# Gated delta-rule attention layer with FIR branches and channel-mix feed-forward

A Trainium2 kernel in raw Bass, and a series of changes to it. Each change is traced through the code, then its result is given.

The kernel first runs once per batch row (`B` = 4). It normalises the tokens, turns them with TensorE transposes, projects, convolves and activates the values, and keeps windows and gates for later. It then walks `N` = 16 chunks of `C` = 64 tokens. Each chunk gets q and k projections, a triangular inverse built in `NL` = 5 levels, a delta-rule state update held in `bank[7]`, a gated output, a residual and a channel-mix feed-forward block. The sync queue moves data, Pool builds several of the block-diagonal copies and the powers, Scalar applies activations and empties PSUM, Vector does elementwise work, and TensorE multiplies and transposes. Order between engines comes from hand-placed semaphores whose thresholds count per batch row or per chunk, and engines also wait on their own earlier work.

## The inputs

The reference program's inputs, by name, type and shape:

~~~text
L0_attn_hidden_states: float32 [4, 1024, 256]
L0_attn_Wq: float32 [256, 256]
L0_attn_Wk: float32 [256, 256]
L0_attn_Wv: float32 [256, 256]
L0_attn_Wb: float32 [4, 256]
L0_attn_conv_q: float32 [256, 4]
L0_attn_conv_k: float32 [256, 4]
L0_attn_conv_v: float32 [256, 4]
L0_attn_fir_s: float32 [4, 64, 3]
L0_attn_fir_m: float32 [4, 64, 15]
L0_attn_fir_l: float32 [4, 64, 63]
L0_attn_gate_w: float32 [4, 5, 256]
L0_attn_gate_b: float32 [4, 5]
L0_attn_log_temp: float32 [4, 1]
L0_attn_eps_param: float32 [4, 1]
L0_attn_norm_w: float32 [64]
L0_attn_Wo: float32 [256, 256]
L0_ffn_W_r: float32 [256, 256]
L0_ffn_W_k: float32 [256, 256]
L0_ffn_W_v: float32 [256, 256]
L0_ffn_mu_r: float32 [256]
L0_ffn_mu_k: float32 [256]
~~~

## The kernel

This version passes the check below. Parts that the changes do not touch are left out, as marked.

~~~python
from contextlib import ExitStack
import concourse.bass as bass
from concourse import mybir
F32 = mybir.dt.float32
ALU = mybir.AluOpType
ACT = mybir.ActivationFunctionType
AX = mybir.AxisListType.X
P = 128
B, L, D, H = 4, 1024, 256, 4
DK = D // H
C = 64
N = L // C
HALVES = D // P
PAIRS = H // 2
U = PAIRS * B
G4 = B
BLK = B * N
TAPS = 4
PAD = TAPS - 1
LP = L + PAD
NG = 6
LTAPS, MTAPS = 64, 16
LEVELS = (2, 4, 8, 16, 32)
NL = len(LEVELS)
GC = 64
FG = D // GC
EPS, L2EPS = 1e-5, 1e-6
G_SHIFTED, G_STEPS = 5, 11
C_ID, C_R, C_LOW, C_UP, C_NM1, C_LV, C_HS = 0, 128, 192, 256, 320, 384, 384 + 64 * NL
NCONST = C_HS + 2
NSMALL = 3 * HALVES * TAPS + 2 * HALVES + 1 + PAIRS * 5 + 2 * PAIRS
def build(nc, x, out, wgate, consts, smalls, wq, wk, wv, wo, wr, wfk, wfv, fl, fms):
    ctx = ExitStack()
    with ctx:
        def sb(name, shape):
            return ctx.enter_context(nc.sbuf_tensor(name, shape, F32))
        def sem(name):
            return ctx.enter_context(nc.semaphore(name))
        xnT_dram = nc.dram_tensor("xnT_scratch", (P, HALVES, B, LP), F32, kind="Internal").ap()
        v_dram = nc.dram_tensor("v_scratch", (N, P, U, DK), F32, kind="Internal").ap()
# ... lines 41 to 47 left out
        def level_mask(l):
            return cst[:, C_LV + C * l:C_LV + C * (l + 1)]
# ... lines 50 to 63 left out
        A_V = BLK * D
        A_T = 3 * C * GC
# ... lines 66 to 69 left out
        def carve(whole, at, *shape):
            n = 1
            for k in shape:
                n *= k
            view = whole[:, at[0]:at[0] + n]
            at[0] += n
            if len(shape) == 2:
                return view.rearrange("p (a b) -> p a b", b=shape[1])
            if len(shape) == 3:
                return view.rearrange("p (a b c) -> p a b c", b=shape[1], c=shape[2])
            return view
        M_TILES = L // P
        SA = 2 * M_TILES * D + HALVES * LP + HALVES * (C + L) + N * PAIRS * DK
# ... lines 83 to 99 left out
        def take(*shape):
            return carve(arena, ac, *shape)
# ... lines 102 to 111 left out
        bank = [ctx.enter_context(nc.psum_tensor(f"bank{i}", [P, 512], F32)) for i in range(8)]
# ... lines 113 to 128 left out
        HH = [slice(0, 64), slice(64, 128)]
        N_W = 7 + 1 + 1
        def alone(eng):
            eng.nop(nofuse=True)
        def grp(g):
            return slice(G4 * g, G4 * g + G4)
        def units(ap, k=C):
            return ap.rearrange("p (u k) -> p u k", k=k)
        @block.sync
        def _(sp):
# ... lines 139 to 141 left out
            for key, src in (("v", wv), ("q", wq), ("k", wk), ("o", wo), ("r", wr), ("fk", wfk), ("fv", wfv)):
                sp.dma_start(w[key][:, :, :], src.rearrange("(h p) d -> p h d", p=P)).then_inc(s["weights_in"], 16)
            sp.dma_start(w_gate[:, :, :], wgate.rearrange("(h p) d -> p h d", p=P)).then_inc(s["weights_in"], 16)
            sp.dma_start(small[:, :], smalls).then_inc(s["weights_in"], 16)
            def bands(g):
                for t in range(C):
                    sp.dma_start(toep_l[t + 1:t + 1 + LTAPS, t, :], fl[:, bass.ds(g * GC, GC)]).then_inc(s["toep_l_in"], 16)
            def bands_ms(g):
                for t in range(C):
                    sp.dma_start(toep_ms[t + 49:t + 49 + MTAPS, :, t, :], fms[:, :, bass.ds(g * GC, GC)]).then_inc(s["toep_ms_in"], 16)
# ... lines 152 to 156 left out
            def xT_store(b):
                sp.wait_ge(s["a_xT_out"], b * 4 + 4)
                alone(sp)
                sp.dma_start(xnT_dram[:, :, b, :], xnT).then_inc(s["a_xT_stored"], 16)
            def v_store(b):
                sp.wait_ge(s["a_vb"], b * 16 + 16)
                alone(sp)
                for pr in range(PAIRS):
                    sp.dma_start(v_dst[:, pr, b], vb[:, :, pr, :]).then_inc(s["a_vb_stored"], 16)
            with sp.Fori(0, B - 1) as b:
                xT_store(b)
                sp.wait_ge(s["a_normed"], b * 8 + 8)
                alone(sp)
                sp.dma_start(xa, x_flat[:, b + 1]).then_inc(s["xa_in"], 16)
# ... lines 171 to 180 left out
            def chunk_in(n):
                sp.wait_ge(s["proj"], n * 4)
                alone(sp)
                for hf in range(HALVES):
                    sp.dma_start(xwin[:, hf], xnT_dram[:, hf, :, bass.ds(n * C, C + PAD)]).then_inc(s["window_in"], 16)
                sp.wait_ge(s["vp"], n * 1)
                alone(sp)
                sp.wait_ge(s["ov"], n * 2)
                alone(sp)
                sp.dma_start(v_c, v_dram[n]).then_inc(s["v_in"], 16)
            def rows_in(n):
                sp.wait_ge(s["x1"], n * 1)
                alone(sp)
                for bb in range(2):
                    for j in range(2):
                        sp.dma_start(x_in[HH[bb], j, :], x4[2 * j + bb, n]).then_inc(s["x_in"], 16)
            def rows_out(n):
                sp.wait_ge(s["y_out"], n * 1 + 1)
                alone(sp)
                for bb in range(2):
                    for j in range(2):
                        sp.dma_start(out4[2 * j + bb, n], y_out[HH[bb], j, :]).then_inc(s["stored"], 16)
            sp.wait_ge(s["fir_mm"], 12 * FG)
            sp.wait_ge(s["a_xT_stored"], 16 * B)
# ... lines 205 to 214 left out
        def _(pool):
# ... lines 216 to 220 left out
            with pool.Fori(0, B) as b:
                pool.wait_ge(s["a_stats"], b * 3 + 3)
                pool.tensor_tensor(rs_a[:, :], ve_a[:, :], neg_half[:, 0:M_TILES], ALU.pow).then_inc(s["a_rs"], 1)
            pool.wait_ge(s["a_win"], 8 * B)
            pool.wait_ge(s["a_gate"], B)
            pool.wait_ge(s["a_xT_stored"], 16 * B)
# ... lines 227 to 244 left out
            pool.wait_ge(s["state_zero"], 1)
            def two(n, sem_name, dst, src, g):
                alone(pool)
                for hh in range(2):
                    pool.tensor_copy(dst[HH[hh], grp(g), HH[hh]], src[HH[hh], grp(g), :]).then_inc(s[sem_name], 1)
            def bd_qk(n):
                for t in range(4):
                    kind, g = t // 2, t % 2
                    pool.wait_ge(s["silu"], n * 4 + t + 1)
                    if kind == 0:
                        pool.wait_ge(s["gram"], n * 2)
                    else:
                        pool.wait_ge(s["omm"], n * 1)
                    two(n, "bd", (kT_bd, qT_bd)[kind], kq[:, :, kind, :], g)
                pool.wait_ge(s["bd"], n * 8 + 8)
            def scalars(n):
                pool.wait_ge(s["sumsq_out"], n * 2 + 2)
                pool.wait_ge(s["scal"], n * 4)
                pool.wait_ge(s["vp"], n * 1)
                pool.tensor_tensor(rk, ssel, neg_half[:, :].rearrange("p (a b) -> p a b", b=U), ALU.pow).then_inc(s["scal"], 1)
                pool.wait_ge(s["scal"], n * 4 + 1)
                beta = gates[:, 5, :, :].rearrange("p r (b n) -> p (r b) n", n=N)[:, :, bass.ds(n, 1)]
                p3 = gates[:, 3, :, :].rearrange("p r (b n) -> p (r b) n", n=N)[:, :, bass.ds(n, 1)]
                rr = rk.rearrange("p a (u o) -> p a u o", o=1)
                one = lambda t: t.rearrange("p a (u o) -> p (a u) o", o=1)
                pool.tensor_tensor(one(bv), beta, rr[:, 0], ALU.mult).then_inc(s["scal"], 1)
                pool.wait_ge(s["o1"], n * 1)
                pool.tensor_tensor(one(qs), p3, rr[:, 1], ALU.mult).then_inc(s["scal"], 1)
                pool.wait_ge(s["scal"], n * 4 + 2)
                pool.wait_ge(s["zs"], n * 2)
                pool.tensor_tensor(d2, bv, rk[:, 0:1], ALU.mult).then_inc(s["scal"], 1)
            def values(n):
                pool.wait_ge(s["v_in"], n * 16 + 16)
                pool.wait_ge(s["umm"], n * 1)
                pool.tensor_tensor(vp, v_c, bv.rearrange("p a (u o) -> p (a u) o", o=1).broadcast_to((P, U, DK)),
                                   ALU.mult).then_inc(s["vp"], 1)
            def direct(n):
                p4 = gates[:, 4, :, :].rearrange("p r (b n) -> p (r b) n", n=N)[:, :, bass.ds(n, 1)]
                local = fir[:, :, :, :].rearrange("p d r (b n) -> p (r b) d n", n=N)[:, :, :, bass.ds(n, 1)]
                pool.wait_ge(s["o2"], n * 1)
                pool.tensor_tensor(ov, v_c, p4.broadcast_to((P, U, DK)), ALU.mult).then_inc(s["ov"], 1)
                pool.wait_ge(s["ov"], n * 2 + 1)
                ov4 = ov.rearrange("p u (d o) -> p u d o", o=1)
                pool.tensor_tensor(ov4, ov4, local, ALU.add).then_inc(s["ov"], 1)
            def bd_m(n):
                for g in range(2):
                    pool.wait_ge(s["mc"], n * 2 + g + 1)
                    two(n, "mbd", M_bd, Mc, g)
                for g in range(2):
                    pool.wait_ge(s["x2"], n * 4 + 2 * g + 2)
                    two(n, "xbd0", X_bd, X2, g)
                pool.wait_ge(s["xbd0"], n * 4 + 4)
            def bd_z(n):
                pool.wait_ge(s["umm"], n * 1)
                for g in range(2):
                    pool.wait_ge(s["z"], n * 12 + 10 + g + 1)
                    two(n, "zbd", Z_bd, Z, g)
                pool.wait_ge(s["zbd"], n * 4 + 4)
            def power(n, src_sem, per, dst_sem, dst, src, k):
                pool.wait_ge(s[src_sem], n * per + per)
                pool.tensor_tensor(dst, src, neg_half[:, 0:k].rearrange("p (a b) -> p a b", a=1) if k == U
                                   else neg_half[:, 0:k], ALU.pow).then_inc(s[dst_sem], 1)
            def halo(n):
                pool.wait_ge(s["mix"], n * 4)
                pool.wait_ge(s["xf"], n * 2)
                alone(pool)
                pool.tensor_copy(xf[:, :, :, 0:1], xf[:, :, :, C:C + 1]).then_inc(s["halo"], 1)
            def first(n):
                bd_qk(n)
                scalars(n)
                pool.wait_ge(s["scal"], n * 4 + 4)
                bd_m(n)
                values(n)
                direct(n)
                pool.wait_ge(s["ov"], n * 2 + 2)
                bd_z(n)
            first(0)
            with pool.Fori(0, N - 1) as n:
                bd_qk(n + 1)
                power(n, "oms", 2, "ro", ro, oms, U)
                scalars(n + 1)
                pool.wait_ge(s["scal"], n * 4 + 8)
                bd_m(n + 1)
                values(n + 1)
                direct(n + 1)
                power(n, "st1", 3, "r1", rs[:, 0], ve[:, 0], 2)
                halo(n)
                power(n, "st2", 3, "r2", rs[:, 1], ve[:, 1], 2)
                power(n, "st3", 3, "r3", rs[:, 2], ve[:, 2], 2)
                pool.wait_ge(s["r3"], n * 1 + 1)
                bd_z(n + 1)
            n = N - 1
            power(n, "oms", 2, "ro", ro, oms, U)
            power(n, "st1", 3, "r1", rs[:, 0], ve[:, 0], 2)
            halo(n)
            power(n, "st2", 3, "r2", rs[:, 1], ve[:, 1], 2)
            power(n, "st3", 3, "r3", rs[:, 2], ve[:, 2], 2)
        @block.scalar
        def _(act):
            act.wait_ge(s["weights_in"], 16 * N_W)
            act.wait_ge(s["pads_set"], 2)
            def a_xT_out(b, q):
                act.wait_ge(s["a_xT"], b * 4 + q + 1)
                if q == 0:
                    act.wait_ge(s["a_proj"], b * 8)
                    act.wait_ge(s["a_gate"], b * 1)
                    act.wait_ge(s["a_xT_stored"], b * 16)
                act.activation(xnT[:, :, PAD + 256 * q:PAD + 256 * q + 256],
                               bank[q % 2][:, :].rearrange("p (h t) -> p h t", h=HALVES), ACT.Copy).then_inc(s["a_xT_out"], 1)
            def a_tap(b, i):
                act.wait_ge(s["a_proj"], b * 8 + i + 1)
                act.wait_ge(s["a_vT"], b * 8 + (i - 1 if i >= 2 else 0))
                act.activation(cva[:, i % 2, :], bank[2 + i % 2][:, PAD:PAD + 256], ACT.Copy,
                               scale=conv_w[:, 2, i % 2, PAD:PAD + 1]).then_inc(s["a_tap"], 1)
            def a_silu(b, i):
                act.wait_ge(s["a_conv"], b * 24 + 3 * i + 3)
                act.wait_ge(s["a_win"], b * 8)
                act.activation(vT[:, i % 2, C + 256 * (i // 2):C + 256 * (i // 2) + 256], cva[:, i % 2, :],
                               ACT.Silu).then_inc(s["a_vT"], 1)
            def a_win_out(b, i):
                act.wait_ge(s["a_vb"], b * 16 + 2 * i + 2)
                act.activation(vwin[:, P * (i % 2):P * (i % 2) + P, bass.ds(b * N + 4 * (i // 2), 4)],
                               bank[4 + i % 2][:, :].rearrange("p (k c) -> p c k", k=4), ACT.Copy).then_inc(s["a_win_out"], 1)
            with act.Fori(0, B) as b:
                a_xT_out(b, 0)
                a_xT_out(b, 1)
                for q in range(4):
                    a_tap(b, 2 * q)
                    a_tap(b, 2 * q + 1)
                    if q < 2:
                        a_xT_out(b, q + 2)
                    a_silu(b, 2 * q)
                    a_silu(b, 2 * q + 1)
                    if q >= 1:
                        a_win_out(b, 2 * q - 2)
                        a_win_out(b, 2 * q - 1)
                a_win_out(b, 6)
                a_win_out(b, 7)
            act.activation(inv_temp[:, :], inv_temp[:, :], ACT.Exp, scale=-1.0).then_inc(s["g_exp"], 1)
            act.wait_ge(s["a_gate_out"], 8 * B)
            act.activation(gates[:, 5], gates[:, 5], ACT.Tanh, scale=0.5).then_inc(s["g_exp"], 1)
            act.wait_ge(s["g_step"], G_SHIFTED)
            act.activation(gates[:, 0:5], gates[:, 0:5], ACT.Exp).then_inc(s["g_exp"], 1)
            act.wait_ge(s["fir_mm"], 12 * FG)
            act.wait_ge(s["bd_zero"], 1)
            def tap(n, t):
                act.wait_ge(s["proj"], n * 4 + t + 1)
                act.wait_ge(s["silu"], n * 4)
                act.activation(cv[:, t], bank[t % 2][:, 0:B * (C + PAD)].rearrange("p (b t) -> p b t", b=B)[:, :, PAD:],
                               ACT.Copy, scale=conv_w[:, 1 - t // 2, t % 2, PAD:PAD + 1]).then_inc(s["tap"], 1)
            def silu(n, t):
                kind, g = t // 2, t % 2
                act.wait_ge(s["conv"], n * 12 + 3 * t + 3)
                act.wait_ge(s["gram"], n * 2)
                act.wait_ge(s["bd"], n * 8)
                act.wait_ge(s["square"], n * 4)
                act.activation(kq[:, grp(g), kind, :], cv[:, t], ACT.Silu).then_inc(s["silu"], 1)
            def square(n, t):
                kind, g = t // 2, t % 2
                act.wait_ge(s["silu"], n * 4 + t + 1)
                act.wait_ge(s["sumsq"], n * 1)
                for twice in range(2):
                    last = act.activation(sq[:, U * kind + G4 * g:U * kind + G4 * g + G4, twice, :], kq[:, grp(g), kind, :],
                                          ACT.Square)
                last.then_inc(s["square"], 1)
            def kbd_out(n):
                act.wait_ge(s["state"], n * 1)
                for g in range(2):
                    act.wait_ge(s["ktr"], n * 2 + g + 1)
                    act.activation(k_bd[:, grp(g), :], units(bank[g][:, :], P), ACT.Copy).then_inc(s["kbd"], 1)
            def wbd_out(n):
                act.wait_ge(s["umm"], n * 1)
                for g in range(2):
                    act.wait_ge(s["wmm"], n * 2 + g + 1)
                    for hh in range(2):
                        act.activation(wT_bd[HH[hh], grp(g), HH[hh]], units(bank[2 + g][HH[hh], 0:256]), ACT.Copy,
                                       scale=-1.0).then_inc(s["wbd"], 1)
            def u_out(n):
                act.wait_ge(s["umm"], n * 1 + 1)
                act.activation(ut, units(bank[4][:, :]), ACT.Copy).then_inc(s["ut"], 1)
            def state_out(n):
                act.wait_ge(s["state"], n * 1 + 1)
                act.wait_ge(s["omm"], n * 1 + 1)
                act.activation(S, units(bank[7][:, :]), ACT.Copy).then_inc(s["S"], 1)
            def o_square(n):
                act.wait_ge(s["o2"], n * 1 + 1)
                act.activation(osq, o2, ACT.Square).then_inc(s["osq"], 1)
            def oT_out(n):
                act.wait_ge(s["oT_mm"], n * 1 + 1)
                act.activation(oT, units(bank[4][:, :]), ACT.Copy, scale=norm_w[:, 0:1]).then_inc(s["oT"], 1)
            def xf_out(n):
                act.wait_ge(s["xT"], n * 1 + 1)
                act.wait_ge(s["halo"], n * 1 + 1)
                for hf in range(HALVES):
                    act.activation(xf[:, hf, :, 1:], bank[4][:, 256 * hf:256 * hf + 256].rearrange("p (b t) -> p b t", b=B),
                                   ACT.Copy).then_inc(s["xf"], 1)
            def ffn_act(n):
                act.wait_ge(s["kmm"], n * 1 + 1)
                act.wait_ge(s["ka"], n * 1)
                act.activation(rl, bank[5][:, :].rearrange("p (h t) -> p h t", h=2), ACT.Relu).then_inc(s["rl"], 1)
                act.wait_ge(s["rl"], n * 1 + 1)
                act.activation(ka, rl, ACT.Square).then_inc(s["ka"], 1)
                act.wait_ge(s["rmm"], n * 1 + 1)
                act.activation(th, bank[6][:, :].rearrange("p (j c) -> p j c", j=2), ACT.Tanh, scale=0.5).then_inc(s["th"], 1)
            def qk(n, kind):
                for g in range(2):
                    tap(n, 2 * kind + g)
                for g in range(2):
                    silu(n, 2 * kind + g)
                for g in range(2):
                    square(n, 2 * kind + g)
            qk(0, 0)
            qk(0, 1)
# ... lines 458 to 482 left out
        @block.vector
        def _(dve):
            dve.wait_ge(s["weights_in"], 16 * N_W)
            dve.wait_ge(s["consts_in"], 16)
            def a_norm(b):
                dve.wait_ge(s["xa_in"], b * 16 + 16)
                dve.wait_ge(s["a_normed"], b * 8)
                for m in range(M_TILES):
                    last = nc.vector.bn_stats(stats_a[:, m, :], xa[:, m, :])
                last.then_inc(s["a_stats"], 1)
                dve.wait_ge(s["a_stats"], b * 3 + 1)
                alone(dve)
                for m in range(M_TILES):
                    last = nc.vector.bn_aggr(mv_a[:, m, :], stats_a[:, m, :])
                last.then_inc(s["a_stats"], 1)
                dve.wait_ge(s["a_stats"], b * 3 + 2)
                nc.vector.tensor_scalar(ve_a[:, :].rearrange("p (m o) -> p m o", o=1), mv_a[:, :, 1:2], EPS, None,
                                        ALU.add).then_inc(s["a_stats"], 1)
                dve.wait_ge(s["a_rs"], b * 1 + 1)
                dve.wait_ge(s["a_xT"], b * 4)
                for m in range(M_TILES):
                    nc.vector.tensor_scalar(xna[:, m, :], xa[:, m, :], mv_a[:, m, 0:1], rs_a[:, m:m + 1],
                                            ALU.subtract, ALU.mult).then_inc(s["a_normed"], 1)
            def a_conv(b, i):
                for j in range(PAD):
                    if j == 0:
                        dve.wait_ge(s["a_tap"], b * 8 + i + 1)
                    else:
                        dve.wait_ge(s["a_conv"], b * 24 + 3 * i + j)
                    nc.vector.scalar_tensor_tensor(cva[:, i % 2, :], bank[2 + i % 2][:, j:j + 256],
                                                   conv_w[:, 2, i % 2, j:j + 1], cva[:, i % 2, :],
                                                   ALU.mult, ALU.add).then_inc(s["a_conv"], 1)
            def a_vb(b, i):
                q, pr = i // 2, i % 2
                dve.wait_ge(s["a_win"], b * 8 + i + 1)
                dve.wait_ge(s["a_vb_stored"], b * 32)
                for hh in range(2):
                    nc.vector.tensor_copy(vb[HH[hh], 4 * q:4 * q + 4, pr, :],
                                          units(bank[4 + pr][64:128, :], P)[:, :, HH[hh]]).then_inc(s["a_vb"], 1)
            def a_gates(b):
                dve.wait_ge(s["a_gate"], b * 1 + 1)
                dst = gates.rearrange("p g r (b m two) -> p b g r m two", b=B, two=2)
                for par in range(2):
                    src = bank[6][HH[par], 0:M_TILES * H * NG].rearrange("p (m h g) -> p h g m", h=H, g=NG)
                    for hh in range(2):
                        for pr in range(PAIRS):
                            nc.vector.tensor_copy(dst[HH[hh], b, :, pr, :, par], src[:, 2 * pr + hh]).then_inc(s["a_gate_out"], 1)
            with dve.Fori(0, B) as b:
                a_norm(b)
# ... lines 532 to 541 left out
            def then(ins):
                steps[0] += 1
                ins.then_inc(s["g_step"], 1)
                dve.wait_ge(s["g_step"], steps[0])
# ... lines 546 to 589 left out
            def over(ap, u=G4):
                return ap.rearrange("p (o k) -> p o k", o=1).broadcast_to((ap.shape[0], u, C))
            def per_row(ap, g=None):
                v = ap.rearrange("p a (u o) -> p (a u) o", o=1)
                return v.broadcast_to((P, U, C)) if g is None else v[:, grp(g)].broadcast_to((P, G4, C))
            def conv(n, t):
                ps = bank[t % 2][:, 0:B * (C + PAD)].rearrange("p (b t) -> p b t", b=B)
                for j in range(PAD):
                    if j == 0:
                        dve.wait_ge(s["tap"], n * 4 + t + 1)
                    else:
                        dve.wait_ge(s["conv"], n * 12 + 3 * t + j)
                    nc.vector.scalar_tensor_tensor(cv[:, t], ps[:, :, j:j + C], conv_w[:, 1 - t // 2, t % 2, j:j + 1],
                                                   cv[:, t], ALU.mult, ALU.add).then_inc(s["conv"], 1)
            def sumsq_out(n):
                dve.wait_ge(s["sumsq"], n * 1 + 1)
                src = bank[2][:, 0:4 * U].rearrange("p (a u h) -> p a u h", a=2, h=2)
                for hh in range(2):
                    nc.vector.tensor_scalar(ssel[HH[hh]].rearrange("p a (u o) -> p a u o", o=1),
                                            src[HH[hh], :, :, hh:hh + 1], L2EPS, None, ALU.add).then_inc(s["sumsq_out"], 1)
            def m_parts(n):
                for g in range(2):
                    dve.wait_ge(s["gram"], n * 2 + g + 1)
                    dve.wait_ge(s["mc"], n * 2)
                    nc.vector.tensor_tensor(Mt[:, grp(g)], units(bank[g][:, :], P)[:, :, 0:C], over(low), ALU.mult).then_inc(s["mt"], 1)
                for g in range(2):
                    dve.wait_ge(s["mt"], n * 2 + g + 1)
                    dve.wait_ge(s["scal"], n * 4 + 4)
                    dve.wait_ge(s["x2"], n * 4)
                    nc.vector.tensor_tensor(Mc[:, grp(g)], Mt[:, grp(g)], per_row(d2, g), ALU.mult).then_inc(s["mc"], 1)
                for g in range(2):
                    dve.wait_ge(s["mc"], n * 2 + g + 1)
                    dve.wait_ge(s["z"], n * 12)
                    nc.vector.tensor_tensor(X2[:, grp(g)], Mc[:, grp(g)], over(negpairs), ALU.mult).then_inc(s["x2"], 1)
                    dve.wait_ge(s["x2"], n * 4 + 2 * g + 1)
                    nc.vector.tensor_tensor(X2[:, grp(g)], X2[:, grp(g)], over(rstack), ALU.add).then_inc(s["x2"], 1)
                for g in range(2):
                    dve.wait_ge(s["x2"], n * 4 + 2 * g + 2)
                    dve.wait_ge(s["zs"], n * 2)
                    dve.wait_ge(s["zbd"], n * 4)
                    nc.vector.transpose(Z[:, grp(g)], X2[:, grp(g)]).then_inc(s["z"], 1)
            def at_parts(n):
                dve.wait_ge(s["omm"], n * 1)
                for g in range(2):
                    for hh in range(2):
                        nc.vector.tensor_tensor(atT_bd[HH[hh], grp(g), HH[hh]], units(bank[g][HH[hh], :], P)[:, :, C:P],
                                                over(up[HH[hh]]), ALU.mult).then_inc(s["at"], 1)
# ... lines 637 to 649 left out
            def z_scaled(n):
                for g in range(2):
                    dve.wait_ge(s["z"], n * 12 + 10 + g + 1)
                    nc.vector.tensor_tensor(Zs[:, grp(g)], Z[:, grp(g)], per_row(d2, g), ALU.mult).then_inc(s["zs"], 1)
            def o_parts(n):
                dve.wait_ge(s["omm"], n * 1 + 1)
                dve.wait_ge(s["o2"], n * 1)
                nc.vector.tensor_tensor(o1, units(bank[5][:, :]), per_row(qs), ALU.mult).then_inc(s["o1"], 1)
                dve.wait_ge(s["o1"], n * 1 + 1)
                dve.wait_ge(s["ov"], n * 2 + 2)
                dve.wait_ge(s["obd"], n * 2)
                nc.vector.tensor_tensor(o2, o1, ov, ALU.add).then_inc(s["o2"], 1)
            def o_meansq(n):
                dve.wait_ge(s["osq"], n * 1 + 1)
                nc.vector.tensor_reduce(oms[:, 0], osq, AX, ALU.add).then_inc(s["oms"], 1)
                dve.wait_ge(s["oms"], n * 2 + 1)
                nc.vector.tensor_scalar(oms[:, 0], oms[:, 0], 1.0 / DK, EPS, ALU.mult, ALU.add).then_inc(s["oms"], 1)
            def o_normed(n):
                dve.wait_ge(s["ro"], n * 1 + 1)
                for hh in range(2):
                    nc.vector.tensor_tensor(o_bd[HH[hh], :, HH[hh]], o2[HH[hh]], per_row(ro)[HH[hh]], ALU.mult).then_inc(s["obd"], 1)
            def row_stats(n, i, name, src, eps, normed):
                dve.wait_ge(s[normed], n * 1)
                dve.wait_ge(s[name], n * 3)
                for j in range(2):
                    last = nc.vector.bn_stats(bn[:, i, j, :], src[:, j, :])
                last.then_inc(s[name], 1)
                dve.wait_ge(s[name], n * 3 + 1)
                alone(dve)
                for j in range(2):
                    last = nc.vector.bn_aggr(mv[:, i, j, :], bn[:, i, j, :])
                last.then_inc(s[name], 1)
                dve.wait_ge(s[name], n * 3 + 2)
                nc.vector.tensor_scalar(ve[:, i].rearrange("p (j o) -> p j o", o=1), mv[:, i, :, 1:2], eps, None,
                                        ALU.add).then_inc(s[name], 1)
            def row_norm(n, i, dst, src, name):
                for j in range(2):
                    last = nc.vector.tensor_scalar(dst[:, j, :], src[:, j, :], mv[:, i, j, 0:1], rs[:, i, j:j + 1],
                                                   ALU.subtract, ALU.mult)
                last.then_inc(s[name], 1)
            def y_stats(n):
                dve.wait_ge(s["ymm"], n * 1 + 1)
                row_stats(n, 0, "st1", bank[5][:, :].rearrange("p (j c) -> p j c", j=2), EPS, "t1")
            def residual(n):
                dve.wait_ge(s["r1"], n * 1 + 1)
                dve.wait_ge(s["x1"], n * 1)
                row_norm(n, 0, t1, bank[5][:, :].rearrange("p (j c) -> p j c", j=2), "t1")
                dve.wait_ge(s["t1"], n * 1 + 1)
                dve.wait_ge(s["x_in"], n * 64 + 64)
                dve.wait_ge(s["y_out"], n * 1)
                nc.vector.tensor_tensor(x1, t1, x_in, ALU.add).then_inc(s["x1"], 1)
                dve.wait_ge(s["x1"], n * 1 + 1)
                row_stats(n, 1, "st2", x1, EPS, "xn2")
            def x_normed(n):
                dve.wait_ge(s["r2"], n * 1 + 1)
                row_norm(n, 1, xn2, x1, "xn2")
            def mixes(n):
                dve.wait_ge(s["xf"], n * 2 + 2)
                dve.wait_ge(s["mix"], n * 4)
                for hf in range(HALVES):
                    nc.vector.tensor_tensor(dx[:, hf].rearrange("p (b t) -> p b t", b=B), xf[:, hf, :, 1:],
                                            xf[:, hf, :, 0:C], ALU.subtract).then_inc(s["dx"], 1)
                dve.wait_ge(s["dx"], n * 2 + 2)
                for i, dst in ((1, xk), (0, xr)):
                    for hf in range(HALVES):
                        nc.vector.scalar_tensor_tensor(dst[:, hf].rearrange("p (b t) -> p b t", b=B),
                                                       dx[:, hf].rearrange("p (b t) -> p b t", b=B), mu[:, i, hf:hf + 1],
                                                       xf[:, hf, :, 0:C], ALU.mult, ALU.add).then_inc(s["mix"], 1)
            def ffn_out(n):
                dve.wait_ge(s["vmm"], n * 1 + 1)
                dve.wait_ge(s["th"], n * 1 + 1)
                dve.wait_ge(s["t3"], n * 1)
                nc.vector.scalar_tensor_tensor(f2, th, 1.0, bank[6][:, :].rearrange("p (j c) -> p j c", j=2),
                                               ALU.add, ALU.mult).then_inc(s["f2"], 1)
                dve.wait_ge(s["f2"], n * 1 + 1)
                row_stats(n, 2, "st3", f2, 4 * EPS, "t3")
            def store_ready(n):
                dve.wait_ge(s["r3"], n * 1 + 1)
                dve.wait_ge(s["y_out"], n * 1)
                row_norm(n, 2, t3, f2, "t3")
                dve.wait_ge(s["t3"], n * 1 + 1)
                dve.wait_ge(s["stored"], n * 64)
                nc.vector.tensor_tensor(y_out, t3, x1, ALU.add).then_inc(s["y_out"], 1)
            for t in range(4):
                conv(0, t)
# ... lines 735 to 774 left out
        def _(pe):
# ... lines 776 to 778 left out
            def a_xT(b, q):
                pe.wait_ge(s["a_normed"], b * 8 + 2 * q + 2)
                pe.wait_ge(s["a_xT_out"], b * 4 + (q - 1 if q >= 1 else 0))
                for hf in range(HALVES):
                    for k in range(2):
                        last = nc.tensor.transpose(bank[q % 2][:, 256 * hf + P * k:256 * hf + P * k + P],
                                                   xna[:, 2 * q + k, P * hf:P * hf + P], ident)
                last.then_inc(s["a_xT"], 1)
            def a_proj(b, q):
                pe.wait_ge(s["a_xT_out"], b * 4 + q + 1)
                for oh in range(2):
                    i = 2 * q + oh
                    pe.wait_ge(s["a_conv"], b * 24 + (3 * (i - 1) if i >= 2 else 0))
                    for kh in range(HALVES):
                        last = mm(bank[2 + oh][:, 0:PAD + 256], w["v"][:, kh, P * oh:P * oh + P],
                                  xnT[:, kh, 256 * q:256 * q + 256 + PAD], start=(kh == 0), stop=(kh == 1))
                    last.then_inc(s["a_proj"], 1)
            def a_win(b, i):
                q, pr = i // 2, i % 2
                pe.wait_ge(s["a_vT"], b * 8 + i + 1)
                pe.wait_ge(s["a_win_out"], b * 8 + (i - 1 if i >= 2 else 0))
                pe.wait_ge(s["a_vb"], b * 16 + (2 * (i - 1) if i >= 2 else 0))
                for k in range(4):
                    at_ = C * (4 * q + k)
                    last = nc.tensor.transpose(bank[4 + pr][:, P * k:P * k + P], vT[:, pr, at_:at_ + P], ident)
                last.then_inc(s["a_win"], 1)
            def a_gate(b):
                pe.wait_ge(s["a_gate_out"], b * 8)
                for m in range(M_TILES):
                    for kh in range(HALVES):
                        last = mm(bank[6][:, H * NG * m:H * NG * (m + 1)], xnT[:, kh, PAD + P * m:PAD + P * m + P],
                                  w_gate[:, kh, :], start=(kh == 0), stop=(kh == 1))
                last.then_inc(s["a_gate"], 1)
            with pe.Fori(0, B) as b:
# ... lines 813 to 828 left out
                a_win(b, 7)
            pe.wait_ge(s["a_win_out"], 8 * B)
            pe.wait_ge(s["a_gate_out"], 8 * B)
            pe.wait_ge(s["a_conv"], 24 * B)
            pe.wait_ge(s["a_vb"], 16 * B)
            for g in range(FG):
                for f in range(3):
# ... lines 836 to 866 left out
            def sumsq(n):
                pe.wait_ge(s["square"], n * 4 + 4)
                pe.wait_ge(s["wbd"], n * 4)
                for a in range(2 * U):
                    last = mm(bank[2][:, 2 * a:2 * a + 2], sq[:, a].rearrange("p two t -> p (two t)"), headsel, start=True, stop=True)
                last.then_inc(s["sumsq"], 1)
            def k_turn(n):
                for g in range(2):
                    pe.wait_ge(s["bd"], n * 8 + 2 * g + 2)
                    pe.wait_ge(s["conv"], n * 12 + 3 * (2 + g) + 3)
                    for u in range(G4):
                        last = nc.tensor.transpose(bank[g][:, P * u:P * u + P], kT_bd[:, G4 * g + u, :], ident)
                    last.then_inc(s["ktr"], 1)
            def gram(n):
                pe.wait_ge(s["silu"], n * 4 + 4)
                for g in range(2):
                    pe.wait_ge(s["kbd"], n * 2 + g + 1)
                    for u in range(G4):
                        last = mm(bank[g][:, P * u:P * u + P], kT_bd[:, G4 * g + u, :], kq[:, G4 * g + u],
                                  start=True, stop=True)
                    last.then_inc(s["gram"], 1)
            def level(n, l):
# ... lines 889 to 896 left out
                for g in range(2):
                    pe.wait_ge(s["pm"], n * 2 * NL + 2 * l + g + 1)
                    if l == 0:
                        pe.wait_ge(s["xbd0"], n * 4 + 2 * g + 2)
                    else:
                        pe.wait_ge(s["xbd"], n * 4 * (NL - 1) + 4 * (l - 1) + 2 * g + 2)
# ... lines 903 to 906 left out
            def w_rows(n):
                for g in range(2):
                    pe.wait_ge(s["zs"], n * 2 + g + 1)
                    for u in range(G4):
                        last = mm(bank[2 + g][:, C * u:C * u + C], k_bd[:, G4 * g + u, :], Zs[:, G4 * g + u, :],
                                  start=True, stop=True)
                    last.then_inc(s["wmm"], 1)
            def scan_u(n):
                pe.wait_ge(s["zbd"], n * 4 + 4)
                pe.wait_ge(s["vp"], n * 1 + 1)
                pe.wait_ge(s["wbd"], n * 4 + 4)
                pe.wait_ge(s["S"], n * 1 + 1)
                pe.wait_ge(s["xf"], n * 2)
                for u in range(U):
                    mm(bank[4][:, C * u:C * u + C], Z_bd[:, u, :], vp[:, u, :], start=True, stop=False)
                    last = mm(bank[4][:, C * u:C * u + C], wT_bd[:, u, :], S[:, u, :], start=False, stop=True)
                last.then_inc(s["umm"], 1)
            def scan_state(n):
                pe.wait_ge(s["ut"], n * 1 + 1)
                for u in range(U):
                    last = mm(bank[7][:, C * u:C * u + C], k_bd[:, u, :], ut[:, u, :], start=False, stop=False,
                              skip_group_check=True)
                last.then_inc(s["state"], 1)
            def scan_o(n):
                pe.wait_ge(s["bd"], n * 8 + 8)
                pe.wait_ge(s["at"], n * 4 + 4)
                pe.wait_ge(s["rl"], n * 1)
                for u in range(U):
                    mm(bank[5][:, C * u:C * u + C], qT_bd[:, u, :], S[:, u, :], start=True, stop=False)
                    last = mm(bank[5][:, C * u:C * u + C], atT_bd[:, u, :], ut[:, u, :], start=False, stop=True)
                last.then_inc(s["omm"], 1)
            def o_turn(n):
                pe.wait_ge(s["obd"], n * 2 + 2)
                for u in range(U):
                    last = mm(bank[4][:, C * u:C * u + C], o_bd[:, u, :], rstack, start=True, stop=True)
                last.then_inc(s["oT_mm"], 1)
            def tokens(lhs, wt, dst, k_first=0):
                for j in range(2):
                    for kh in range(HALVES):
                        last = mm(dst[:, 256 * j:256 * j + 256], lhs[:, kh, P * j:P * j + P], wt[:, kh, :],
                                  start=(kh == 0), stop=(kh == 1))
                return last
            def y_rows(n):
                pe.wait_ge(s["oT"], n * 1 + 1)
                pe.wait_ge(s["o1"], n * 1 + 1)
                tokens(oT.rearrange("p (r b) t -> p r (b t)", r=PAIRS), w["o"], bank[5]).then_inc(s["ymm"], 1)
            def x_turn(n):
                pe.wait_ge(s["xn2"], n * 1 + 1)
                for hf in range(HALVES):
                    for j in range(2):
                        last = nc.tensor.transpose(bank[4][:, 256 * hf + P * j:256 * hf + P * j + P],
                                                   xn2[:, j, P * hf:P * hf + P], ident)
                last.then_inc(s["xT"], 1)
            def ffn_in(n):
                pe.wait_ge(s["mix"], n * 4 + 2)
                pe.wait_ge(s["t1"], n * 1 + 1)
                for oh in range(2):
                    for kh in range(HALVES):
                        last = mm(bank[5][:, 256 * oh:256 * oh + 256], w["fk"][:, kh, P * oh:P * oh + P], xk[:, kh, :],
                                  start=(kh == 0), stop=(kh == 1))
                last.then_inc(s["kmm"], 1)
                pe.wait_ge(s["mix"], n * 4 + 4)
                pe.wait_ge(s["f2"], n * 1)
                tokens(xr, w["r"], bank[6]).then_inc(s["rmm"], 1)
            def ffn_v(n):
                pe.wait_ge(s["ka"], n * 1 + 1)
                pe.wait_ge(s["th"], n * 1 + 1)
                tokens(ka, w["fv"], bank[6]).then_inc(s["vmm"], 1)
            proj(0, 0)
            proj(0, 1)
# ... lines 977 to 1027 left out
def kernel(**inputs):
# ... lines 1029 to 1033 left out
    def filt(f, rows):
        f = f.reshape(D, -1)[order].T
        return np.concatenate([np.zeros((rows - f.shape[0], D), f.dtype), f])
    def per_head(v):
        return np.repeat(v.reshape(PAIRS, 2, -1).transpose(1, 0, 2).reshape(2, -1), C, axis=0)
    arrays = {
# ... lines 1040 to 1044 left out
        "smalls": np.concatenate([
            *(g[k].reshape(HALVES, P, TAPS).transpose(1, 0, 2).reshape(P, -1) for k in ("attn_conv_q", "attn_conv_k", "attn_conv_v")),
            *(g[k].reshape(HALVES, P).T for k in ("ffn_mu_r", "ffn_mu_k")),
            np.tile(g["attn_norm_w"], 2)[:, None],
# ... lines 1049 to 1054 left out
    a = {k: nc.dram_tensor(k, v.shape, F32, kind="ExternalInput").ap() for k, v in arrays.items()}
    out = nc.dram_tensor("out", (B, L, D), F32, kind="ExternalOutput").ap()
# ... lines 1057 to 1061 left out
~~~

## The check

Each version is built for the chip and then run in the instruction-level simulator with its race detector on. The run must end, and the outputs must be finite and agree with the reference within bounds. A version can fail by a data race (a PSUM bank conflict among them), a semaphore race, a deadlock, NaN or inf, wrong values, a read of memory that it has not written, or a refusal by the build. The simulator fills memory that was never written with NaN and refuses most reads of bytes that still belong to an earlier tile.

## Change 1, to the kernel above

~~~diff
--- before.py
+++ after.py
@@ -610,23 +610,18 @@
             def m_parts(n):
                 for g in range(2):
                     dve.wait_ge(s["gram"], n * 2 + g + 1)
-                    dve.wait_ge(s["mc"], n * 2)
                     nc.vector.tensor_tensor(Mt[:, grp(g)], units(bank[g][:, :], P)[:, :, 0:C], over(low), ALU.mult).then_inc(s["mt"], 1)
                 for g in range(2):
                     dve.wait_ge(s["mt"], n * 2 + g + 1)
                     dve.wait_ge(s["scal"], n * 4 + 4)
-                    dve.wait_ge(s["x2"], n * 4)
                     nc.vector.tensor_tensor(Mc[:, grp(g)], Mt[:, grp(g)], per_row(d2, g), ALU.mult).then_inc(s["mc"], 1)
                 for g in range(2):
                     dve.wait_ge(s["mc"], n * 2 + g + 1)
-                    dve.wait_ge(s["z"], n * 12)
                     nc.vector.tensor_tensor(X2[:, grp(g)], Mc[:, grp(g)], over(negpairs), ALU.mult).then_inc(s["x2"], 1)
                     dve.wait_ge(s["x2"], n * 4 + 2 * g + 1)
                     nc.vector.tensor_tensor(X2[:, grp(g)], X2[:, grp(g)], over(rstack), ALU.add).then_inc(s["x2"], 1)
                 for g in range(2):
                     dve.wait_ge(s["x2"], n * 4 + 2 * g + 2)
-                    dve.wait_ge(s["zs"], n * 2)
-                    dve.wait_ge(s["zbd"], n * 4)
                     nc.vector.transpose(Z[:, grp(g)], X2[:, grp(g)]).then_inc(s["z"], 1)
             def at_parts(n):
                 dve.wait_ge(s["omm"], n * 1)
~~~

The change drops from `m_parts` the waits on `mc`, `x2`, `z`, `zs` and `zbd` that refer to earlier chunks. Two things are to be checked: whether other waits still order each rewrite of `Mt`, `Mc` and `X2` after the Vector engine's own earlier reads, and whether Pool's `bd_z` copies have finished reading `Z` before the next chunk's transpose writes it.

`Mt` of chunk n is written behind `gram`, `n * 2 + g + 1`. Going back from that count, `gram(n)` waits on `kbd`, `kbd_out(n)` on `state` n, `scan_state(n-1)` on `ut` n, `u_out(n-1)` on `umm` n, and `scan_u(n-1)` on `zbd` 4n. `bd_z(n-1)` raises the last of those only after `z` has reached 12n. Vector raises a chunk's `z` after its `x2`, and `x2` after its `mc`. The count therefore includes `mc` 2n, which closes the reads of `Mt`, `x2` 4n for `Mc`, and `z` for `X2`. The new `Mc` and `X2` follow `Mt` through `mt` and `mc`.

The transpose into `Z` waits on `x2`, `n * 4 + 2 * g + 2`, which again lies behind `gram`. `bd_z` makes four copies per chunk, each raising `zbd` by 1, and `scan_u(n-1)` waits for all 4n. It also waits on `wbd` 4n, which needs `wmm` and so `zs` 2n, Vector's own reads of `Z`. For n = 0 every dropped threshold is 0. Both places hold.

Verdict: it passes the check.

Result: the version passed the check.

## Change 2, to the kernel above

~~~diff
--- before.py
+++ after.py
@@ -329,9 +329,9 @@
                 direct(n + 1)
                 power(n, "st1", 3, "r1", rs[:, 0], ve[:, 0], 2)
                 halo(n)
+                bd_m(n + 1)
                 power(n, "st2", 3, "r2", rs[:, 1], ve[:, 1], 2)
                 power(n, "st3", 3, "r3", rs[:, 2], ve[:, 2], 2)
-                pool.wait_ge(s["r3"], n * 1 + 1)
                 bd_z(n + 1)
             n = N - 1
             power(n, "oms", 2, "ro", ro, oms, U)
~~~

The change adds a second `bd_m(n + 1)` call after `halo(n)` in Pool's loop and removes Pool's wait on `r3`. Two things are to be checked: whether nothing Pool issues after the last `power` relies on that `r3` wait, and whether `M_bd`, `X_bd` and the `mbd` and `xbd0` counts are what `level` expects whenever its waits pass.

After the last `power`, Pool issues `bd_z(n + 1)`, which reads `Z` and not `rs`, and `store_ready` waits on `r3` for itself. No value depends on the removed line. It did let a 128-partition instruction finish before 64-partition copies begin, and no printed line shows that `umm` or `z` counts that `power`. That weakness stands later in the pass than the new call.

`bd_m(n + 1)` now runs twice per pass. In pass 0 the second call copies `Mc` into `M_bd` behind `mc` 3 and 4, then `X2` into `X_bd` behind `x2` 6 and 8, all passed by the first call. Between the calls stand `v_in` 32, `umm` 1, `o2` 1, `ov` 3, `st1` 3, `mix` 0 and `xf` 0. The engine counts among them other than Pool's own belong to chunk 0, and no printed line makes any of them count a level of chunk 1. Pool's first wait on a level's own count is `z` in `bd_z(1)`, behind the second call. TensorE's levels of chunk 1 read `M_bd` after the first call, so the rewrite races with the reads of levels 1 to 4.

The counts drift too: `xbd0` is 12 after pass 0, already chunk 2's highest `level` threshold, but one chunk later.

Verdict: it fails with a data race.

Result: the version failed with a data race.

~~~text
RaceCondition: Single-core race (core 0)
WRITE(seq) without proper synchronization with prior op READ(seq) which is PE instruction #1327, but this WRITE is only synchronized with PE instructions through #1326.
Prior Instruction I-3559 :  PE Matmult wait:S[z]>=R[PE_tmp_3438] out=[dt.float32@bank2_set:[[512, 128], [1, 64]]] in=[dt.float32@arena_set+6680:[[28672, 128], [1, 64]], dt.float32@seq_set+4096:[[10374, 128], [1, 128]]] start_tensor_calc=True stop_tensor_calc=True tile_size=(128, 128) tile_position=(0, 0) 
Current Instruction I-790 :  PL TensorCopy out=[dt.float32@seq_set+4096:[[10374, 64], [128, 4], [1, 64]]] in=[dt.float32@arena_set+5656:[[28672, 64], [1, 256]]]  update:S[mbd]++1
~~~

## Change 3, to the kernel above

~~~diff
--- before.py
+++ after.py
@@ -389,7 +389,6 @@
             act.wait_ge(s["bd_zero"], 1)
             def tap(n, t):
                 act.wait_ge(s["proj"], n * 4 + t + 1)
-                act.wait_ge(s["silu"], n * 4)
                 act.activation(cv[:, t], bank[t % 2][:, 0:B * (C + PAD)].rearrange("p (b t) -> p b t", b=B)[:, :, PAD:],
                                ACT.Copy, scale=conv_w[:, 1 - t // 2, t % 2, PAD:PAD + 1]).then_inc(s["tap"], 1)
             def silu(n, t):
@@ -397,7 +396,6 @@
                 act.wait_ge(s["conv"], n * 12 + 3 * t + 3)
                 act.wait_ge(s["gram"], n * 2)
                 act.wait_ge(s["bd"], n * 8)
-                act.wait_ge(s["square"], n * 4)
                 act.activation(kq[:, grp(g), kind, :], cv[:, t], ACT.Silu).then_inc(s["silu"], 1)
             def square(n, t):
                 kind, g = t // 2, t % 2
@@ -440,7 +438,6 @@
                                    ACT.Copy).then_inc(s["xf"], 1)
             def ffn_act(n):
                 act.wait_ge(s["kmm"], n * 1 + 1)
-                act.wait_ge(s["ka"], n * 1)
                 act.activation(rl, bank[5][:, :].rearrange("p (h t) -> p h t", h=2), ACT.Relu).then_inc(s["rl"], 1)
                 act.wait_ge(s["rl"], n * 1 + 1)
                 act.activation(ka, rl, ACT.Square).then_inc(s["ka"], 1)
@@ -486,7 +483,6 @@
             dve.wait_ge(s["consts_in"], 16)
             def a_norm(b):
                 dve.wait_ge(s["xa_in"], b * 16 + 16)
-                dve.wait_ge(s["a_normed"], b * 8)
                 for m in range(M_TILES):
                     last = nc.vector.bn_stats(stats_a[:, m, :], xa[:, m, :])
                 last.then_inc(s["a_stats"], 1)
~~~

The change removes four waits by an engine on its own earlier work: `silu` in `tap`, `square` in `silu`, `ka` in `ffn_act` and `a_normed` in `a_norm`. Two things are to be checked: whether `xa_in` already implies the previous batch's `a_normed` count, and whether remaining waits order each rewrite of `cv`, `kq` and `rl` after Scalar's previous reads.

SP waits on `a_normed`, `b * 8 + 8`, before it loads `xa` for batch b+1. The load for batch b therefore leaves only after `a_normed` has reached 8b. `a_norm(b)` waits on `xa_in`, `b * 16 + 16`, which needs that load's full 16, so the dropped threshold is already met. For b = 0 it was 0.

`cv[:, t]` was last read by `silu(n-1, t)`, and `square(n-1, t)`, earlier in Scalar's queue, waits for that `silu` count. `kq` was last read on Scalar by `square(n-1, t)`. `k_turn(n-1)` needs `conv` of t = 2 and 3, hence the taps in `qk(n-1, 1)`, so `kbd_out(n-1)` stands behind that whole call and its squares. Scalar's queue is strict FIFO, `gram(n-1)` waits for `kbd` 2n, and `silu(n, t)` waits on `gram`, `n * 2`.

For `rl`, `kmm` n+1 needs `mix`, `xf`, then `halo(n)`. Pool issues that after `power` on `st3` of chunk n-1, which needs `vmm` n, and `ffn_v(n-1)` waits for `ka` n. Every rewrite is ordered.

Verdict: it passes the check.

Result: the version passed the check.
